# A change to a kernel

A Trainium2 kernel in raw Bass. Each change is traced through the code before it is run; then its result is given, and at the end why.

## The inputs

The reference program's inputs, by name, type and shape:

~~~text
x: float32 [16, 128, 256]
ctx_2048: float32 [16, 128, 256]
L0_attn_Wg: float32 [8, 256, 256]
L0_attn_Wd: float32 [8, 128, 256]
L0_attn_Ng: float32 [8, 256]
L0_attn_Nd: float32 [8, 128]
L0_attn_sWg: float32 [256, 256]
L0_attn_sWd: float32 [128, 256]
L0_attn_sNg: float32 [256]
L0_attn_sNd: float32 [128]
L0_attn_gate_norm_w: float32 [256]
L0_attn_W_gate: float32 [256, 8]
L0_attn_W_shared_gate: float32 [256, 1]
L0_xattn_theta_w: float32 [64, 128]
L0_xattn_theta_b: float32 [64]
L0_xattn_phi_w: float32 [64, 128]
L0_xattn_phi_b: float32 [64]
L0_xattn_g_w: float32 [64, 128]
L0_xattn_g_b: float32 [64]
L0_xattn_ln_gamma: float32 [64, 256]
L0_xattn_ln_beta: float32 [64, 256]
L0_xattn_out_w: float32 [128, 64]
L0_xattn_out_b: float32 [128]
L0_ffn_w1: float32 [1024, 256]
L0_ffn_w2: float32 [1024, 256]
L0_ffn_w3: float32 [256, 1024]
~~~

## The kernel

This version passes the check below. Parts that the changes do not touch are left out, as marked.

~~~python
from contextlib import ExitStack
import concourse.bass as bass
from concourse import mybir
ALU = mybir.AluOpType
ACT = mybir.ActivationFunctionType
AX = mybir.AxisListType
F32 = mybir.dt.float32
BF16 = mybir.dt.bfloat16
I32 = mybir.dt.int32
P = 128
MAGIC = 12582912.0
LN_EPS = 1e-5
BIT_EPS = 1e-8
RMS_EPS = 1e-6
LEAST = 1e-5
LEVELS = 127.0
# ... lines 17 to 19 left out
):
    NT, S, H = x.shape
# ... lines 22 to 24 left out
    I = sWd.shape[0]
    L = theta_wT.shape[1]
    F = w1T.shape[1]
# ... lines 28 to 35 left out
    KH = H // P
    G = 4
    SG = NT // G
    XG = ST // G
    HALF = F // 2
    FK = F // P
# ... lines 42 to 44 left out
    C_WG, C_WD, C_SG, C_SD, C_W = 0, E, 2 * E, 2 * E + 1, 2 * E + 2
    NCOL = 2 * E + 5
    with ExitStack() as stack:
# ... lines 48 to 51 left out
        bank = [stack.enter_context(nc.psum_tensor(f"bank{i}", [P, 512], F32)) for i in range(8)]
# ... lines 53 to 73 left out
        ident = sb("ident", [P, P])
# ... lines 75 to 86 left out
        minus_half = sb("minus_half", [P, 3 * NT])
        magic = sb("magic", [P, 2])
        inv_count = sb("inv_count", [P, NCOL])
        x_sb = sb("x_sb", [P, NT, H])
# ... lines 91 to 150 left out
        wmean = sb("wmean", [P, NCOL])
# ... lines 152 to 170 left out
        tst_act = sb("tst_act", [P, 2])
        act_chain = sem("act_chain")
# ... lines 173 to 175 left out
        up_q = [w_q[:, i, :].rearrange("p (k n) -> p k n", k=KH) for i in range(2)]
        down_q = w_q[:, 2, :].rearrange("p (k n) -> p k n", k=FK)
# ... lines 178 to 186 left out
        mean_all = work_region.take([P, P])
# ... lines 188 to 202 left out
        tstat = work_region.take([P, 2, 4])
# ... lines 204 to 207 left out
        fst = work_region.take([P, 2, 6])
        fmv = work_region.take([P, 2, 2])
        fx = work_region.take([P, 2, 10])
        fxc = work_region.take([P, 2, H])
        fqm = work_region.take([P, 2, H])
        fqT = work_region.take([P, 2, KH, P], BF16)
        fsg = work_region.take([P, 2, HALF])
        fh = work_region.take([P, 2, F])
        fu = work_region.take([P, 2, 12])
        ffn_abs = fh[:, 0, :].bitcast(BF16)
        fsq = work_region.take([P, 2, F], BF16)
        fhm = p_sb[:, 0].rearrange("p b k h -> p (b k h)")
        fhT = p_sb[:, 1].rearrange("p b k h -> p (b k h)")[:, 0:F // 2].bitcast(BF16)
        fo = pT_sb[:, 0]
# ... lines 222 to 260 left out
        ffn_chain, pauses = sem("ffn_chain"), sem("pauses")
# ... lines 262 to 273 left out
        NP = NT // 2
        class Chain:
            def __init__(self, eng, semaphore, per):
                self.eng, self.sem, self.per, self.base, self.k, self.fixed = eng, semaphore, per, 0, 0, 0
            def start(self, base=None):
                self.base, self.k = (self.fixed if base is None else base), 0
            def end(self):
                self.fixed += self.k
            def mark(self, ins):
                self.k += 1
                ins.then_inc(self.sem, 1)
                return self.k
            def wait(self, k):
                self.eng.wait_ge(self.sem, self.base + k)
            def pause(self):
                self.eng.sem_inc(pauses, 1)
# ... lines 290 to 317 stand in the diff
                    eng.wait_ge(out_done[q], 16 * (j // 2))
            else:
                eng.wait_ge(out_done[q], (j - q) * 8)
        def free(eng, semaphore, value):
            if not isinstance(value, int) or value > 0:
                eng.wait_ge(semaphore, value)
# ... lines 324 to 332 left out
        for i in range(3):
            jobs.append(([(w_f[:, i, :], C_W + i)], w_f[:, i, :], w_q[:, i, :]))
# ... lines 335 to 341 left out
        def _(sp):
            def by_tiles(c, ap):
                return ap[:, c * G * P:(c + 1) * G * P]
            for c in range(SG):
                sp.dma_start(x_sb[:, c * G:(c + 1) * G, :],
# ... lines 347 to 408 left out
        def _(pool):
            chained = [0]
            def link(ins):
                chained[0] += 1
                ins.then_inc(pool_chain, 1)
                pool.wait_ge(pool_chain, chained[0])
# ... lines 415 to 428 left out
            nc.gpsimd.iota(slot_at[:, :, :], [[P, ST], [-CAP, E]], base=0, channel_multiplier=1,
                           **kw).then_inc(const_pool, 1)
            nc.gpsimd.memset(minus_half[:, :], -0.5).then_inc(const_pool, 1)
            pool.wait_ge(const_pool, 9)
            for c in range(SG):
                pool.wait_ge(varg_done, 3 * (c + 1))
                nc.gpsimd.tensor_tensor(tsc[:, :, c * G:(c + 1) * G], varg[:, :, c * G:(c + 1) * G],
                                        minus_half[:, 0:3 * G].rearrange("p (a j) -> p a j", a=3),
                                        ALU.pow).then_inc(tsc_done, 1)
            pool.wait_ge(rows_out, 16)
            pool.wait_ge(slot_ready, 1)
            for tile in range(ST):
                nc.gpsimd.indirect_dma_start(
                    xg[:, tile, :], None, rows_dram,
                    bass.IndirectOffsetOnAxis(ap=slot_tok[:, tile:tile + 1], axis=0)).then_inc(xg_in[tile // G], 16)
            for n in range(NGR):
                pool.wait_ge(e_v, n + 1)
                nc.gpsimd.tensor_tensor(m2[:, n % 2, 2, :], m2[:, n % 2, 1, :], minus_half[:, 0:G],
                                        ALU.pow).then_inc(e_r, 1)
# ... lines 448 to 450 left out
            def gather(p):
                for j in (2 * p, 2 * p + 1):
                    for k in range(2):
                        nc.gpsimd.indirect_dma_start(
                            yg[:, k, j, :], None, y_dram,
                            bass.IndirectOffsetOnAxis(ap=tok_slot[:, k, j:j + 1], axis=0)).then_inc(yg_in[p], 16)
            gather(0)
# ... lines 458 to 464 stand in the diff
                    t = tst[:, last % 2]
                    nc.gpsimd.tensor_tensor(t[:, 8:10], t[:, 6:8], minus_half[:, 0:2], ALU.pow).then_inc(a_trstd, 1)
                if ahead is not None:
                    pool.wait_ge(a_var, ahead + 1)
                    v = bvar[:, ahead % 2]
                    nc.gpsimd.tensor_tensor(v[:, :, 1], v[:, :, 0], minus_half[:, 0:2], ALU.pow).then_inc(a_rstd, 1)
                if p + 3 < NP:
                    gather(p + 3)
                if here is not None:
                    pool.wait_ge(ctx_here[here % 2], 16 * (here // 2 + 1))
                    pool.wait_ge(a_xln, here + 1)
                    xp = x_sb[:, 2 * here:2 * here + 2, :]
                    nc.gpsimd.tensor_tensor(xp, xp, ctx_sb[:, here % 2], ALU.add).then_inc(a_res, 1)
# ... lines 478 to 493 stand in the diff
            def mark(ins):
                chained[0] += 1
                ins.then_inc(dve_chain, 1)
                return chained[0]
            def await_(count):
                dve.wait_ge(dve_chain, count)
            def link(ins):
                await_(mark(ins))
            nc.vector.memset(ones[:, :], 1.0).then_inc(const_dve, 1)
            nc.vector.memset(ones_bf[:, :], 1.0).then_inc(const_dve, 1)
            nc.vector.memset(magic[:, 0:1], MAGIC).then_inc(const_dve, 1)
            nc.vector.memset(magic[:, 1:2], -MAGIC).then_inc(const_dve, 1)
            link(nc.vector.memset(not_first[:, :, :], 1.0))
            nc.vector.memset(not_first[:, :, 0:1], 0.0).then_inc(const_dve, 1)
            for a, b, n in ((C_WG, C_WD, H * 2 * I), (C_WD, C_SG, I * H), (C_SG, C_SD, H * 2 * I),
                            (C_SD, C_W, I * H), (C_W, NCOL, F * H)):
                nc.vector.memset(inv_count[:, a:b], 1.0 / n).then_inc(const_dve, 1)
            dve.wait_ge(const_pool, 1)
            for dst, how in ((own_expert, "q (e h) -> q e h"), (own_row, "q (t r) -> q r t"),
                             (own_tile, "q (t r) -> q t r")):
                n = {"h": DH} if "h" in how else {"r": RT}
                nc.vector.tensor_reduce(dst[:, :], ident[0:Q, 0:Q].rearrange(how, **n), AX.X,
                                        ALU.add).then_inc(const_dve, 1)
            for c in range(SG):
                dve.wait_ge(x_in[c], 16)
                for j in range(c * G, c * G + G):
                    nc.vector.bn_stats(st[:, j, :], x_sb[:, j, :]).then_inc(st_done, 1)
                for j in range(c * G, c * G + G):
                    dve.wait_ge(st_done, j + 1)
                    nc.vector.bn_aggr(mv[:, j, :], st[:, j, :]).then_inc(mv_done, 1)
# ... lines 524 to 527 left out
                for a, eps in enumerate((BIT_EPS, RMS_EPS, None)):
                    mul, add = (1.0, LN_EPS) if eps is None else (1.0 + eps, LN_EPS * eps)
# ... lines 530 to 712 left out
            for n in range(NGR + 2):
                ahead, here, back, last = groups_at(n)
                if back is not None:
# ... lines 716 to 718 left out
                    up_rms = mark(nc.vector.tensor_tensor(u[:, 4, :], u[:, 2, :], s[:, 5, :], ALU.mult))
                if ahead is not None:
                    ahead_rows(ahead)
                if back is not None:
# ... lines 723 to 727 left out
                    inverse = mark(nc.vector.reciprocal(u[:, 7, :], u[:, 6, :]))
# ... lines 729 to 760 left out
                if here is not None:
# ... lines 762 to 766 left out
                    nc.vector.tensor_scalar(u[:, 1, :], u[:, 0, :], 1.0 / I, BIT_EPS, ALU.mult,
                                            ALU.add).then_inc(e_v, 1)
                for m in jobs_at.get(n - 1, ()):
                    clip_weights(m)
                if last is not None:
# ... lines 772 to 774 left out
                    for t in range(G):
# ... lines 776 to 778 left out
                        scale = m2[:, b, 8, t:t + 1]
                        if shared:
                            xt = x_sb[:, g * G + t, :]
                            nc.vector.scalar_tensor_tensor(out=xt, in0=src, scalar=scale, in1=xt, op0=ALU.mult,
                                                           op1=ALU.add).then_inc(e_out, 1)
                        else:
                            nc.vector.tensor_scalar(y_st[:, g % 2, t, :], src, scale, None,
                                                    ALU.mult).then_inc(e_out, 1)
# ... lines 787 to 793 stand in the diff
                    weight_scales(bank[1][:, H + 4:H + 7], C_W, NCOL)
                    dve.wait_ge(wmean_done, 2)
                    link(nc.vector.reciprocal(winv[:, C_W:NCOL], wmean[:, C_W:NCOL]))
                if p - 1 in FFN_JOB_AT:
                    clip_weights(FFN_JOB_AT[p - 1])
# ... lines 799 to 805 stand in the diff
                    for b in range(2):
                        nc.vector.scalar_tensor_tensor(out=tx[:, :, b, :], in0=tx[:, :, b, :], scalar=t[:, b:b + 1],
                                                       in1=gamma_sb[:, :, :], op0=ALU.subtract,
                                                       op1=ALU.mult).then_inc(a_h1, 1)
                if ahead is not None:
                    dve.wait_ge(y_here, ahead + 1)
                    for k in range(2):
                        for b in range(2):
# ... lines 814 to 816 left out
                            nc.vector.scalar_tensor_tensor(out=x_sb[:, j, :], in0=yg[:, k, j, :],
                                                           scalar=tok_w[:, k, j:j + 1], in1=x_sb[:, j, :],
                                                           op0=ALU.mult, op1=ALU.add).then_inc(a_x, 1)
                if last is not None:
# ... lines 821 to 823 left out
                    for b in range(2):
                        dve.wait_ge(a_h1, 2 * last + 1 + b)
                        nc.vector.scalar_tensor_tensor(out=h_sb[:, :, b, :], in0=tx[:, :, b, :],
                                                       scalar=t[:, 8 + b:9 + b], in1=beta_sb[:, :, :], op0=ALU.mult,
                                                       op1=ALU.add).then_inc(a_h2, 1)
                if back is not None:
                    dve.wait_ge(a_exp, 4 * back + 4)
                    nc.vector.reciprocal(rinv[:, back % 2], rsum[:, back % 2]).then_inc(a_rinv, 1)
# ... lines 832 to 852 left out
                if here is not None:
                    for b in range(2):
                        dve.wait_ge(a_s, 2 * here + 1 + b)
                        free(dve, a_exp, 4 * here)
                        nc.vector.tensor_reduce(nmax[:, b, :], bank[2 + b][:, :].rearrange("p (c s) -> p c s", c=KH),
                                                AX.X, ALU.max, negate=True).then_inc(a_max, 1)
# ... lines 859 to 867 left out
                if back is not None:
# ... lines 869 to 871 left out
                    nc.vector.tensor_reduce(tstat[:, back % 2, 0:2], tx.rearrange("p c b l -> p b c l"), AX.XY,
                                            ALU.add).then_inc(a_sum, 1)
# ... lines 874 to 879 left out
                if last is not None:
                    dve.wait_ge(a_wo, 2 * last + 2)
                    dve.wait_ge(a_res, last + 1)
# ... lines 883 to 972 stand in the diff
                nc.scalar.activation(abs_out[:, 0:n], src, ACT.Abs, accum_out=wsum[:, col:col + 1])\
                    .then_inc(wsum_done, 1)
                act.wait_ge(wsum_done, abs_sum.n + 1)
                abs_sum.n += 1
            abs_sum.n = 0
            def whole_rows(n):
                act.wait_ge(e_f1, 2 * n + 1)
                free(act, e_tps, 2 * (n - 1))
                for t in range(G):
                    nc.scalar.activation(qm[:, n % 2, t, :], xn[:, n % 2, t, :], ACT.Identity, bias=magic[:, 0:1],
                                         scale=m1[:, n % 2, 4, t:t + 1]).then_inc(e_qm, 1)
            def rows_transposed(n):
                free(act, e_up, n - 1)
                for i in range(2):
                    act.wait_ge(e_tps, 2 * n + 1 + i)
                    nc.scalar.activation(qT[:, n % 2, 2 * i:2 * i + 2].rearrange("p t k s -> p (t k s)"),
                                         bank[4 + i][:, :], ACT.Identity, bias=magic[:, 1:2]).then_inc(e_qT, 1)
            for c in range(SG):
                act.wait_ge(mean_done, c + 1)
                for j in range(c * G, c * G + G):
                    nc.scalar.activation(rows[:, j, 0:H], x_sb[:, j, :], ACT.Identity,
                                         bias=mean_off[:, j:j + 1]).then_inc(xc_done, 1)
# ... lines 995 to 1001 left out
            nc.scalar.activation(sig[:, 1, :], sig[:, 0, :], ACT.Exp, scale=-1.0).then_inc(sig_exp, 1)
# ... lines 1003 to 1018 left out
            for n in range(NGR + 2):
                ahead, here, back, _last = groups_at(n)
                begun = list(jobs_at.get(n, ()))
                if here is not None:
# ... lines 1023 to 1026 left out
                    for t in range(G):
                        nc.scalar.activation(sg[:, b, t, :], bank[0][:, t * I:(t + 1) * I], ACT.Silu,
                                             scale=m1[:, b, 5, t:t + 1]).then_inc(e_sg, 1)
                if back is not None:
# ... lines 1031 to 1033 left out
                    for t in range(G):
                        nc.scalar.activation(hm[:, b, t, :], hn[:, b, t, :], ACT.Identity, bias=magic[:, 0:1],
                                             scale=m2[:, b, 10, t:t + 1]).then_inc(e_hm, 1)
                if ahead is not None:
                    whole_rows(ahead)
                if here is not None:
                    b = here % 2
                    act.wait_ge(e_h, here + 1)
                    for t in range(G):
                        nc.scalar.activation(sq_out[:, b, t, :], hh[:, b, t, :], ACT.Square,
                                             accum_out=m2[:, b, 9, t:t + 1]).then_inc(e_sq, 1)
# ... lines 1045 to 1048 left out
                if back is not None:
                    b = back % 2
                    act.wait_ge(e_t2, back + 1)
                    free(act, e_dn, 2 * (back - 1))
                    nc.scalar.activation(hT[:, b].rearrange("p t i -> p (t i)"), bank[6][:, :], ACT.Identity,
                                         bias=magic[:, 1:2]).then_inc(e_hT, 1)
                for m in begun:
# ... lines 1056 to 1062 stand in the diff
                        act.wait_ge(a_pT, 2 * back + 1 + b)
                        free(act, a_tx, back)
                        nc.scalar.activation(pT_sb[:, b].rearrange("p c t -> p (c t)"), bank[4 + b][:, :],
                                             ACT.Copy).then_inc(a_pTsb, 1)
                if here is not None:
# ... lines 1068 to 1070 left out
                    nc.scalar.activation(th_sb[:, :], bank[0][:, 0:H], ACT.Identity,
                                         bias=abias[:, 0:1]).then_inc(a_thsb, 1)
                    nc.scalar.activation(ph_sb[:, :], bank[0][:, H:2 * H], ACT.Identity,
                                         bias=abias[:, 1:2]).then_inc(a_phsb, 1)
# ... lines 1075 to 1078 left out
                if p in FFN_ABS_AT:
                    i = FFN_ABS_AT[p]
                    act.wait_ge(fw_in, 48)
                    act.wait_ge(wsum_done, C_W + i)
                    nc.scalar.activation(ffn_abs[:, :], w_f[:, i, :], ACT.Abs,
                                         accum_out=wsum[:, C_W + i:C_W + i + 1]).then_inc(wsum_done, 1)
                if p in FFN_JOB_AT:
                    less_magic(FFN_JOB_AT[p])
                if here is not None:
                    for b in range(2):
# ... lines 1089 to 1091 left out
                        for c in range(KH):
                            nc.scalar.activation(p_sb[:, here % 2, b, c, :], bank[2 + b][:, c * H:(c + 1) * H],
                                                 ACT.Exp, bias=nmax[:, b, c:c + 1],
                                                 accum_out=rsum[:, here % 2, c, b:b + 1]).then_inc(a_exp, 1)
                if back is not None:
                    act.wait_ge(a_txsb, back + 1)
                    free(act, a_stps, back - 1)
                    for b in range(2):
                        free(act, a_sq, 2 * back + b)
                        nc.scalar.activation(tx_sq[:, :, :], tx_sb[:, back % 2, :, b, :], ACT.Square,
                                             accum_out=tstat[:, back % 2, 2 + b:3 + b]).then_inc(a_sq, 1)
                if ahead is not None:
                    act.wait_ge(a_nmr, ahead + 1)
                    free(act, a_g, ahead - 1)
                    for b in range(2):
                        v = bvar[:, ahead % 2, b]
# ... lines 1108 to 1156 stand in the diff
            pe.wait_ge(gw_ready, 3)
            pe.wait_ge(const_dve, 1)
            for k in range(KH):
# ... lines 1160 to 1162 left out
            for c in range(SG + 1):
# ... lines 1164 to 1171 left out
                if c >= 1:
                    pe.wait_ge(lgT_sb, c)
                    for j in range((c - 1) * G, c * G):
                        ins = nc.tensor.transpose(bank[2][:, j * (E + 1):(j + 1) * (E + 1)],
                                                  logits_T[:, j * P:(j + 1) * P], ident[0:E + 1, 0:E + 1])
# ... lines 1177 to 1213 left out
            for n in range(NGR + 2):
# ... lines 1215 to 1250 left out
                if back is not None:
                    free(pe, e_hT, back)
                    for t in range(G):
                        pe.wait_ge(e_hm, G * back + t + 1)
                        ins = nc.tensor.transpose(bank[6][:, t * P:(t + 1) * P], hm[:, back % 2, t, :], ident[:, :])
# ... lines 1256 to 1268 stand in the diff
                        for c in range(KH):
                            for d in range(KH):
                                ins = nc.tensor.transpose(bank[4 + b][:, d * H + c * P:d * H + (c + 1) * P],
                                                          p_sb[:, back % 2, b, c, d * P:(d + 1) * P], ident[:, :])
# ... lines 1273 to 1324 left out
                if last is not None:
                    pe.wait_ge(a_hTsb, last + 1)
                    free(pe, a_xout, last)
# ... lines 1328 to 1332 left out
                                         start=True, stop=True).then_inc(a_wo, 1)
                if back is not None:
                    pe.wait_ge(a_sum, back + 1)
# ... lines 1336 to 1380 stand in the diff
        'L0_xattn_ln_gamma', 'L0_xattn_ln_beta', 'L0_xattn_out_w', 'L0_xattn_out_b', 'L0_ffn_w1', 'L0_ffn_w2',
        'L0_ffn_w3']
_TRANSPOSED = {'L0_xattn_theta_w', 'L0_xattn_phi_w', 'L0_xattn_g_w', 'L0_xattn_ln_gamma', 'L0_xattn_ln_beta',
# ... lines 1384 to 1410 left out
~~~

## The check

Each version is built for the chip and then run in the instruction-level simulator with its race detector on. The run must end, and the outputs must be finite and agree with the reference within bounds. A version can fail by a data race, a semaphore race, a deadlock, NaN or inf, wrong values, a read of memory that it has not written, or a refusal by the build. The simulator fills memory that was never written with NaN and refuses most reads of bytes that still belong to an earlier tile.

## Change 1, to the kernel above

~~~diff
--- before.py
+++ after.py
@@ -290,28 +290,30 @@
             def link(self, ins):
                 self.mark(ins)
                 self.eng.wait_ge(self.sem, self.base + self.k)
-        def steps(eng, step, n, chain=None):
-            def straight(j):
-                if chain:
-                    chain.start()
-                step(j, j % 2, *(0 <= i < n for i in (j + 1, j, j - 1, j - 2)))
-                if chain:
-                    chain.end()
-            for j in range(-1, 4):
-                straight(j)
-            with eng.Fori(0, (n - 6) // 2) as i:
+        def ffn_straight(step, j, chain=None):
+            if chain:
+                chain.start()
+            step(j, j % 2, *(0 <= i < NT for i in (j + 1, j, j - 1, j - 2)))
+            if chain:
+                chain.end()
+        def ffn_rest(eng, step, chain=None):
+            for j in range(1, 4):
+                ffn_straight(step, j, chain)
+            with eng.Fori(0, (NT - 6) // 2) as i:
                 for u in range(2):
                     if chain:
                         chain.start(chain.fixed + chain.per * (2 * i + u))
                     step(2 * i + 4 + u, u, True, True, True, True)
                     assert not chain or chain.k == chain.per, chain.k
             if chain:
-                chain.fixed += chain.per * (n - 6)
-            for j in range(n - 2, n + 2):
-                straight(j)
+                chain.fixed += chain.per * (NT - 6)
+            for j in range(NT - 2, NT + 2):
+                ffn_straight(step, j, chain)
         AW = 6 + 3 + 4
         def pairs_at(p):
             return [i if 0 <= i < NP else None for i in (p + 1, p, p - 1, p - 2)]
+        def mixed_stats(p):
+            return bank[5][:, 0:4] if p == NP - 1 else bank[1][:, H:H + 4]
         def out_free(eng, j, q):
             if isinstance(j, int):
                 if j >= 2:
@@ -458,7 +460,18 @@
             gather(1)
             pool.wait_ge(yg_in[0], 64)
             pool.sem_inc(y_here, 1)
+            def ffn_step(j, q, ahead, here, back, last):
+                if ahead:
+                    pool.wait_ge(f_var, j + 2)
+                    nc.gpsimd.tensor_tensor(fx[:, 1 - q, 1:2], fx[:, 1 - q, 0:1], minus_half[:, 0:1],
+                                            ALU.pow).then_inc(f_c, 1)
+                if here:
+                    pool.wait_ge(f_v, j + 1)
+                    nc.gpsimd.tensor_tensor(fu[:, q, 4:5], fu[:, q, 3:4], minus_half[:, 0:1],
+                                            ALU.pow).then_inc(f_r, 1)
             for p in range(-1, NP + 2):
+                if p >= NP:
+                    ffn_straight(ffn_step, p - NP - 1)
                 ahead, here, _back, last = pairs_at(p)
                 if last is not None:
                     pool.wait_ge(a_tvar, last + 1)
@@ -478,16 +491,7 @@
                 if p + 2 < NP:
                     pool.wait_ge(yg_in[p + 2], 64)
                     pool.sem_inc(y_here, 1)
-            def step(j, q, ahead, here, back, last):
-                if ahead:
-                    pool.wait_ge(f_var, j + 2)
-                    nc.gpsimd.tensor_tensor(fx[:, 1 - q, 1:2], fx[:, 1 - q, 0:1], minus_half[:, 0:1],
-                                            ALU.pow).then_inc(f_c, 1)
-                if here:
-                    pool.wait_ge(f_v, j + 1)
-                    nc.gpsimd.tensor_tensor(fu[:, q, 4:5], fu[:, q, 3:4], minus_half[:, 0:1],
-                                            ALU.pow).then_inc(f_r, 1)
-            steps(pool, step, NT)
+            ffn_rest(pool, ffn_step)
         @block.vector
         def _(dve):
             chained = [0]
@@ -787,7 +791,93 @@
             nc.vector.memset(mean_all[:, :], 1.0 / (L * H)).then_inc(const_dve, 1)
             dve.wait_ge(choice_ready, 2)
             dve.wait_ge(aw_in, 16 * AW)
+            chain = Chain(dve, ffn_chain, 13)
+            def ffn_step(j, q, ahead, here, back, last):
+                link = chain.link
+                r = 1 - q
+                def hidden(i):
+                    dve.wait_ge(f_sg, 2 * j + 1 + i)
+                    nc.vector.tensor_tensor(fh[:, q, i * HALF:(i + 1) * HALF], bank[2 * i + 1][:, :], fsg[:, i, :],
+                                            ALU.mult).then_inc(f_h, 1)
+                if ahead:
+                    xt = x_sb[:, bass.ds(j + 1, 1), :].rearrange("p a h -> p (a h)")
+                    f = fx[:, r, :]
+                    if isinstance(j, int):
+                        dve.wait_ge(a_xout, min((j + 1) // 2 + 1, NP) if j < 1 else NP)
+                    stats = chain.mark(nc.vector.bn_stats(fst[:, r, :], xt))
+                if back:
+                    u = fu[:, r, :]
+                    dve.wait_ge(f_r, j)
+                    up_rms = chain.mark(nc.vector.tensor_scalar(u[:, 5:6], u[:, 4:5], fx[:, r, 6:7], None, ALU.mult))
+                if ahead:
+                    chain.wait(stats)
+                    chain.pause()
+                    mean = chain.mark(nc.vector.bn_aggr(fmv[:, r, :], fst[:, r, :]))
+                if back:
+                    chain.wait(up_rms)
+                    dve.wait_ge(f_amax, j)
+                    greatest = chain.mark(nc.vector.tensor_scalar(u[:, 6:7], u[:, 1:2], u[:, 5:6], LEAST, ALU.mult,
+                                                                  ALU.max))
+                if ahead:
+                    chain.wait(mean)
+                    nc.vector.tensor_scalar(f[:, 0:1], fmv[:, r, 1:2], 1.0 + RMS_EPS, LN_EPS * RMS_EPS, ALU.mult,
+                                            ALU.add).then_inc(f_var, 1)
+                    free(dve, f_qm, j)
+                    centred = chain.mark(nc.vector.tensor_scalar(fxc[:, r, :], xt, fmv[:, r, 0:1], None,
+                                                                 ALU.subtract))
+                if back:
+                    chain.wait(greatest)
+                    inverse = chain.mark(nc.vector.reciprocal(u[:, 7:8], u[:, 6:7]))
+                    chain.mark(nc.vector.tensor_scalar(u[:, 9:10], u[:, 6:7], 1.0 / LEVELS,
+                                                       wmean[:, C_W + 2:C_W + 3], ALU.mult, ALU.mult))
+                    chain.wait(inverse)
+                    nc.vector.tensor_scalar(u[:, 8:9], u[:, 7:8], LEVELS, u[:, 5:6], ALU.mult,
+                                            ALU.mult).then_inc(f_f2, 1)
+                if ahead:
+                    chain.wait(centred)
+                    most = chain.mark(nc.vector.tensor_reduce(f[:, 2:3], fxc[:, r, :], AX.X, ALU.max,
+                                                              apply_absolute_value=True))
+                if here:
+                    hidden(0)
+                if ahead:
+                    chain.wait(most)
+                    dve.wait_ge(f_c, j + 2)
+                    scaled = chain.mark(nc.vector.tensor_scalar(f[:, 3:4], f[:, 2:3], f[:, 1:2], LEAST, ALU.mult,
+                                                                ALU.max))
+                    chain.wait(scaled)
+                    inverse = chain.mark(nc.vector.reciprocal(f[:, 4:5], f[:, 3:4]))
+                    nc.vector.tensor_scalar(f[:, 5:6], f[:, 3:4], 1.0 / LEVELS, wmean[:, C_W:C_W + 1], ALU.mult,
+                                            ALU.mult).then_inc(f_a, 1)
+                    up_scale = chain.mark(nc.vector.tensor_scalar(f[:, 6:7], f[:, 3:4], 1.0 / LEVELS,
+                                                                  wmean[:, C_W + 1:C_W + 2], ALU.mult, ALU.mult))
+                    chain.wait(inverse)
+                    nc.vector.tensor_scalar(f[:, 7:8], f[:, 4:5], LEVELS, f[:, 1:2], ALU.mult,
+                                            ALU.mult).then_inc(f_f1, 1)
+                    chain.wait(up_scale)
+                    chain.mark(nc.vector.tensor_tensor(f[:, 8:9], f[:, 6:7], f[:, 6:7], ALU.mult))
+                if here:
+                    hidden(1)
+                if here:
+                    u = fu[:, q, :]
+                    dve.wait_ge(f_h, 2 * j + 2)
+                    nc.vector.tensor_reduce(u[:, 1:2], fh[:, q, :], AX.X, ALU.max,
+                                            apply_absolute_value=True).then_inc(f_amax, 1)
+                if here:
+                    u = fu[:, q, :]
+                    dve.wait_ge(f_sq, j + 1)
+                    link(nc.vector.tensor_scalar(u[:, 2:3], u[:, 0:1], fx[:, q, 8:9], None, ALU.mult))
+                    nc.vector.tensor_scalar(u[:, 3:4], u[:, 2:3], 1.0 / F, RMS_EPS, ALU.mult,
+                                            ALU.add).then_inc(f_v, 1)
+                if last:
+                    dve.wait_ge(ffn_chain, chain.base + chain.k)
+                    dve.wait_ge(f_down, j - 1)
+                    xt = x_sb[:, bass.ds(j - 2, 1), :].rearrange("p a h -> p (a h)")
+                    out_free(dve, j - 2, q)
+                    nc.vector.scalar_tensor_tensor(out=fo[:, q, :], in0=bank[7][:, 0:H], scalar=fu[:, q, 9:10],
+                                                   in1=xt, op0=ALU.mult, op1=ALU.add).then_inc(f_o, 1)
             for p in range(-1, NP + 2):
+                if p >= NP:
+                    ffn_straight(ffn_step, p - NP - 1, chain)
                 ahead, here, back, last = pairs_at(p)
                 if p == max(FFN_ABS_AT) + 1:
                     dve.wait_ge(fwtot_ps, 1)
@@ -799,7 +889,7 @@
                 if last is not None:
                     t, tx = tst[:, last % 2], tx_sb[:, last % 2]
                     dve.wait_ge(a_stps, last + 1)
-                    link(nc.vector.tensor_copy(t[:, 0:4], bank[1][:, H:H + 4]))
+                    link(nc.vector.tensor_copy(t[:, 0:4], mixed_stats(last)))
                     link(nc.vector.tensor_tensor(t[:, 4:6], t[:, 0:2], t[:, 0:2], ALU.mult))
                     nc.vector.scalar_tensor_tensor(out=t[:, 6:8], in0=t[:, 2:4], scalar=LN_EPS, in1=t[:, 4:6],
                                                    op0=ALU.add, op1=ALU.subtract).then_inc(a_tvar, 1)
@@ -883,90 +973,7 @@
                     xp = x_sb[:, last * 2:last * 2 + 2, :].rearrange("p b h -> p (b h)")
                     nc.vector.scalar_tensor_tensor(out=xp, in0=bank[7][:, :], scalar=abias[:, 2:3], in1=xp,
                                                    op0=ALU.add, op1=ALU.add).then_inc(a_xout, 1)
-            chain = Chain(dve, ffn_chain, 13)
-            def step(j, q, ahead, here, back, last):
-                link = chain.link
-                r = 1 - q
-                def hidden(i):
-                    dve.wait_ge(f_sg, 2 * j + 1 + i)
-                    nc.vector.tensor_tensor(fh[:, q, i * HALF:(i + 1) * HALF], bank[2 * i + 1][:, :], fsg[:, i, :],
-                                            ALU.mult).then_inc(f_h, 1)
-                if ahead:
-                    xt = x_sb[:, bass.ds(j + 1, 1), :].rearrange("p a h -> p (a h)")
-                    f = fx[:, r, :]
-                    stats = chain.mark(nc.vector.bn_stats(fst[:, r, :], xt))
-                if back:
-                    u = fu[:, r, :]
-                    dve.wait_ge(f_r, j)
-                    up_rms = chain.mark(nc.vector.tensor_scalar(u[:, 5:6], u[:, 4:5], fx[:, r, 6:7], None, ALU.mult))
-                if ahead:
-                    chain.wait(stats)
-                    chain.pause()
-                    mean = chain.mark(nc.vector.bn_aggr(fmv[:, r, :], fst[:, r, :]))
-                if back:
-                    chain.wait(up_rms)
-                    dve.wait_ge(f_amax, j)
-                    greatest = chain.mark(nc.vector.tensor_scalar(u[:, 6:7], u[:, 1:2], u[:, 5:6], LEAST, ALU.mult,
-                                                                  ALU.max))
-                if ahead:
-                    chain.wait(mean)
-                    nc.vector.tensor_scalar(f[:, 0:1], fmv[:, r, 1:2], 1.0 + RMS_EPS, LN_EPS * RMS_EPS, ALU.mult,
-                                            ALU.add).then_inc(f_var, 1)
-                    free(dve, f_qm, j)
-                    centred = chain.mark(nc.vector.tensor_scalar(fxc[:, r, :], xt, fmv[:, r, 0:1], None,
-                                                                 ALU.subtract))
-                if back:
-                    chain.wait(greatest)
-                    inverse = chain.mark(nc.vector.reciprocal(u[:, 7:8], u[:, 6:7]))
-                    chain.mark(nc.vector.tensor_scalar(u[:, 9:10], u[:, 6:7], 1.0 / LEVELS,
-                                                       wmean[:, C_W + 2:C_W + 3], ALU.mult, ALU.mult))
-                    chain.wait(inverse)
-                    nc.vector.tensor_scalar(u[:, 8:9], u[:, 7:8], LEVELS, u[:, 5:6], ALU.mult,
-                                            ALU.mult).then_inc(f_f2, 1)
-                if ahead:
-                    chain.wait(centred)
-                    most = chain.mark(nc.vector.tensor_reduce(f[:, 2:3], fxc[:, r, :], AX.X, ALU.max,
-                                                              apply_absolute_value=True))
-                if here:
-                    hidden(0)
-                if ahead:
-                    chain.wait(most)
-                    dve.wait_ge(f_c, j + 2)
-                    scaled = chain.mark(nc.vector.tensor_scalar(f[:, 3:4], f[:, 2:3], f[:, 1:2], LEAST, ALU.mult,
-                                                                ALU.max))
-                    chain.wait(scaled)
-                    inverse = chain.mark(nc.vector.reciprocal(f[:, 4:5], f[:, 3:4]))
-                    nc.vector.tensor_scalar(f[:, 5:6], f[:, 3:4], 1.0 / LEVELS, wmean[:, C_W:C_W + 1], ALU.mult,
-                                            ALU.mult).then_inc(f_a, 1)
-                    up_scale = chain.mark(nc.vector.tensor_scalar(f[:, 6:7], f[:, 3:4], 1.0 / LEVELS,
-                                                                  wmean[:, C_W + 1:C_W + 2], ALU.mult, ALU.mult))
-                    chain.wait(inverse)
-                    nc.vector.tensor_scalar(f[:, 7:8], f[:, 4:5], LEVELS, f[:, 1:2], ALU.mult,
-                                            ALU.mult).then_inc(f_f1, 1)
-                    chain.wait(up_scale)
-                    chain.mark(nc.vector.tensor_tensor(f[:, 8:9], f[:, 6:7], f[:, 6:7], ALU.mult))
-                if here:
-                    hidden(1)
-                if here:
-                    u = fu[:, q, :]
-                    dve.wait_ge(f_h, 2 * j + 2)
-                    nc.vector.tensor_reduce(u[:, 1:2], fh[:, q, :], AX.X, ALU.max,
-                                            apply_absolute_value=True).then_inc(f_amax, 1)
-                if here:
-                    u = fu[:, q, :]
-                    dve.wait_ge(f_sq, j + 1)
-                    link(nc.vector.tensor_scalar(u[:, 2:3], u[:, 0:1], fx[:, q, 8:9], None, ALU.mult))
-                    nc.vector.tensor_scalar(u[:, 3:4], u[:, 2:3], 1.0 / F, RMS_EPS, ALU.mult,
-                                            ALU.add).then_inc(f_v, 1)
-                if last:
-                    dve.wait_ge(ffn_chain, chain.base + chain.k)
-                    dve.wait_ge(f_down, j - 1)
-                    xt = x_sb[:, bass.ds(j - 2, 1), :].rearrange("p a h -> p (a h)")
-                    out_free(dve, j - 2, q)
-                    nc.vector.scalar_tensor_tensor(out=fo[:, q, :], in0=bank[7][:, 0:H], scalar=fu[:, q, 9:10],
-                                                   in1=xt, op0=ALU.mult, op1=ALU.add).then_inc(f_o, 1)
-            dve.wait_ge(a_xout, NP)
-            steps(dve, step, NT, chain)
+            ffn_rest(dve, ffn_step, chain)
         @block.scalar
         def _(act):
             def abs_sum(src, col, n):
@@ -1056,7 +1063,50 @@
                     less_magic(m)
             nc.scalar.activation(tst_act[:, 0:1], magic[:, 0:1], ACT.Exp, scale=0.0).then_inc(act_chain, 1)
             act.wait_ge(aw_in, 16 * AW)
+            def ffn_step(j, q, ahead, here, back, last):
+                r = 1 - q
+                def gate(i):
+                    act.wait_ge(f_a, j + 1)
+                    act.wait_ge(f_up, 2 * j + 1 + i)
+                    free(act, f_h, 2 * j - 1 + i)
+                    nc.scalar.activation(fsg[:, i, :], bank[2 * i][:, :], ACT.Silu,
+                                         scale=fx[:, q, 5:6]).then_inc(f_sg, 1)
+                def whole_hidden(i):
+                    if i == 0:
+                        act.wait_ge(f_t3, j)
+                        free(act, f_down, j - 1)
+                    nc.scalar.activation(fhT[:, i * HALF:(i + 1) * HALF], bank[5 + i][:, :], ACT.Identity,
+                                         bias=magic[:, 1:2]).then_inc(f_hT, 1)
+                if here:
+                    gate(0)
+                if here:
+                    gate(1)
+                if back:
+                    act.wait_ge(f_f2, j)
+                    free(act, f_t3, j - 1)
+                    nc.scalar.activation(fhm[:, :], fh[:, r, :], ACT.Identity, bias=magic[:, 0:1],
+                                         scale=fu[:, r, 8:9]).then_inc(f_hm, 1)
+                if ahead:
+                    act.wait_ge(f_f1, j + 2)
+                    free(act, f_t1, j)
+                    nc.scalar.activation(fqm[:, r, :], fxc[:, r, :], ACT.Identity, bias=magic[:, 0:1],
+                                         scale=fx[:, r, 7:8]).then_inc(f_qm, 1)
+                if here:
+                    act.wait_ge(f_h, 2 * j + 2)
+                    nc.scalar.activation(fsq[:, q, :], fh[:, q, :], ACT.Square,
+                                         accum_out=fu[:, q, 0:1]).then_inc(f_sq, 1)
+                if ahead:
+                    act.wait_ge(f_t1, j + 2)
+                    free(act, f_up, 2 * j)
+                    nc.scalar.activation(fqT[:, r].rearrange("p k t -> p (k t)"), bank[4][:, 0:H], ACT.Identity,
+                                         bias=magic[:, 1:2]).then_inc(f_qT, 1)
+                if back:
+                    whole_hidden(0)
+                if back:
+                    whole_hidden(1)
             for p in range(-1, NP + 2):
+                if p >= NP:
+                    ffn_straight(ffn_step, p - NP - 1)
                 ahead, here, back, last = pairs_at(p)
                 if back is not None:
                     for b in range(2):
@@ -1108,49 +1158,7 @@
                         ins = nc.scalar.activation(xln[:, ahead % 2, b, :], x_sb[:, ahead * 2 + b, :], ACT.Identity,
                                                    bias=v[:, 2:3], scale=v[:, 1:2])
                     ins.then_inc(a_xln, 1)
-            nc.scalar.activation(tst_act[:, 1:2], magic[:, 0:1], ACT.Silu, scale=0.0).then_inc(act_chain, 1)
-            def step(j, q, ahead, here, back, last):
-                r = 1 - q
-                def gate(i):
-                    act.wait_ge(f_a, j + 1)
-                    act.wait_ge(f_up, 2 * j + 1 + i)
-                    free(act, f_h, 2 * j - 1 + i)
-                    nc.scalar.activation(fsg[:, i, :], bank[2 * i][:, :], ACT.Silu,
-                                         scale=fx[:, q, 5:6]).then_inc(f_sg, 1)
-                def whole_hidden(i):
-                    if i == 0:
-                        act.wait_ge(f_t3, j)
-                        free(act, f_down, j - 1)
-                    nc.scalar.activation(fhT[:, i * HALF:(i + 1) * HALF], bank[5 + i][:, :], ACT.Identity,
-                                         bias=magic[:, 1:2]).then_inc(f_hT, 1)
-                if here:
-                    gate(0)
-                if here:
-                    gate(1)
-                if back:
-                    act.wait_ge(f_f2, j)
-                    free(act, f_t3, j - 1)
-                    nc.scalar.activation(fhm[:, :], fh[:, r, :], ACT.Identity, bias=magic[:, 0:1],
-                                         scale=fu[:, r, 8:9]).then_inc(f_hm, 1)
-                if ahead:
-                    act.wait_ge(f_f1, j + 2)
-                    free(act, f_t1, j)
-                    nc.scalar.activation(fqm[:, r, :], fxc[:, r, :], ACT.Identity, bias=magic[:, 0:1],
-                                         scale=fx[:, r, 7:8]).then_inc(f_qm, 1)
-                if here:
-                    act.wait_ge(f_h, 2 * j + 2)
-                    nc.scalar.activation(fsq[:, q, :], fh[:, q, :], ACT.Square,
-                                         accum_out=fu[:, q, 0:1]).then_inc(f_sq, 1)
-                if ahead:
-                    act.wait_ge(f_t1, j + 2)
-                    free(act, f_up, 2 * j)
-                    nc.scalar.activation(fqT[:, r].rearrange("p k t -> p (k t)"), bank[4][:, 0:H], ACT.Identity,
-                                         bias=magic[:, 1:2]).then_inc(f_qT, 1)
-                if back:
-                    whole_hidden(0)
-                if back:
-                    whole_hidden(1)
-            steps(act, step, NT)
+            ffn_rest(act, ffn_step)
         @block.tensor
         def _(pe):
             pe.wait_ge(const_pool, 1)
@@ -1256,13 +1264,53 @@
                     ins.then_inc(e_t2, 1)
             pe.wait_ge(const_dve, 15)
             pe.wait_ge(aw_in, 16 * AW)
+            def ffn_step(j, q, ahead, here, back, last):
+                r = 1 - q
+                def up(i):
+                    pe.wait_ge(f_qT, j + 1)
+                    free(pe, f_h, 2 * j - 1 + i)
+                    for u in range(2):
+                        for k in range(KH):
+                            ins = nc.tensor.matmul(bank[2 * i + u][:, :], fqT[:, q, k, :],
+                                                   up_q[u][:, k, i * HALF:(i + 1) * HALF], start=(k == 0),
+                                                   stop=(k == KH - 1))
+                    ins.then_inc(f_up, 1)
+                if here:
+                    up(0)
+                if here:
+                    up(1)
+                if last:
+                    pe.wait_ge(f_hT, 2 * (j - 1))
+                    free(pe, f_o, j - 2)
+                    for k in range(FK):
+                        ins = nc.tensor.matmul(bank[7][:, 0:H], fhT[:, k * P:(k + 1) * P], down_q[:, k, :],
+                                               start=(k == 0), stop=(k == FK - 1))
+                    ins.then_inc(f_down, 1)
+                if back:
+                    pe.wait_ge(f_hm, j)
+                    free(pe, f_hT, 2 * (j - 1))
+                    for k in range(FK):
+                        ins = nc.tensor.transpose(bank[5 + k // 4][:, (k % 4) * P:(k % 4 + 1) * P],
+                                                  fhm[:, k * P:(k + 1) * P], ident[:, :])
+                    ins.then_inc(f_t3, 1)
+                if ahead:
+                    pe.wait_ge(f_qm, j + 2)
+                    free(pe, f_qT, j + 1)
+                    for k in range(KH):
+                        ins = nc.tensor.transpose(bank[4][:, k * P:(k + 1) * P], fqm[:, r, k * P:(k + 1) * P],
+                                                  ident[:, :])
+                    ins.then_inc(f_t1, 1)
             for p in range(-1, NP + 2):
+                if p >= NP:
+                    ffn_straight(ffn_step, p - NP - 1)
                 _ahead, here, back, last = pairs_at(p)
                 if p == max(FFN_ABS_AT) + 1:
                     pe.wait_ge(wsum_done, NCOL)
                     nc.tensor.matmul(bank[1][:, H + 4:H + 7], ones[:, :], wsum[:, C_W:NCOL], start=True,
                                      stop=True).then_inc(fwtot_ps, 1)
                 if back is not None:
+                    if back == NP - 1:
+                        pe.wait_ge(f_qT, 1)
                     for b in range(2):
                         pe.wait_ge(a_exp, 4 * back + 2 * b + 2)
                         free(pe, a_pTsb, 2 * back - 1 + b)
@@ -1336,45 +1384,9 @@
                     pe.wait_ge(a_sq, 2 * back + 2)
                     if here is not None:
                         pe.wait_ge(a_gsb, here + 1)
-                    nc.tensor.matmul(bank[1][:, H:H + 4], mean_all[:, :], tstat[:, back % 2, :], start=True,
+                    nc.tensor.matmul(mixed_stats(back), mean_all[:, :], tstat[:, back % 2, :], start=True,
                                      stop=True).then_inc(a_stps, 1)
-            def step(j, q, ahead, here, back, last):
-                r = 1 - q
-                def up(i):
-                    pe.wait_ge(f_qT, j + 1)
-                    free(pe, f_h, 2 * j - 1 + i)
-                    for u in range(2):
-                        for k in range(KH):
-                            ins = nc.tensor.matmul(bank[2 * i + u][:, :], fqT[:, q, k, :],
-                                                   up_q[u][:, k, i * HALF:(i + 1) * HALF], start=(k == 0),
-                                                   stop=(k == KH - 1))
-                    ins.then_inc(f_up, 1)
-                if here:
-                    up(0)
-                if here:
-                    up(1)
-                if last:
-                    pe.wait_ge(f_hT, 2 * (j - 1))
-                    free(pe, f_o, j - 2)
-                    for k in range(FK):
-                        ins = nc.tensor.matmul(bank[7][:, 0:H], fhT[:, k * P:(k + 1) * P], down_q[:, k, :],
-                                               start=(k == 0), stop=(k == FK - 1))
-                    ins.then_inc(f_down, 1)
-                if back:
-                    pe.wait_ge(f_hm, j)
-                    free(pe, f_hT, 2 * (j - 1))
-                    for k in range(FK):
-                        ins = nc.tensor.transpose(bank[5 + k // 4][:, (k % 4) * P:(k % 4 + 1) * P],
-                                                  fhm[:, k * P:(k + 1) * P], ident[:, :])
-                    ins.then_inc(f_t3, 1)
-                if ahead:
-                    pe.wait_ge(f_qm, j + 2)
-                    free(pe, f_qT, j + 1)
-                    for k in range(KH):
-                        ins = nc.tensor.transpose(bank[4][:, k * P:(k + 1) * P], fqm[:, r, k * P:(k + 1) * P],
-                                                  ident[:, :])
-                    ins.then_inc(f_t1, 1)
-            steps(pe, step, NT)
+            ffn_rest(pe, ffn_step)
 _INS = ['x', 'ctx_2048', 'L0_attn_Wg', 'L0_attn_Wd', 'L0_attn_Ng', 'L0_attn_Nd', 'L0_attn_sWg', 'L0_attn_sWd',
         'L0_attn_sNg', 'L0_attn_sNd', 'L0_attn_gate_norm_w', 'L0_attn_W_gate', 'L0_attn_W_shared_gate',
         'L0_xattn_theta_w', 'L0_xattn_theta_b', 'L0_xattn_phi_w', 'L0_xattn_phi_b', 'L0_xattn_g_w', 'L0_xattn_g_b',
~~~

### Trace

1. Hunks in diff order.
 - `steps` splits into `ffn_straight` (one step) and `ffn_rest` (j = 1..3, the Fori, NT-2..NT+1). `mixed_stats(p)` gives `bank[5][:, 0:4]` for pair NP-1, else `bank[1][:, H:H + 4]`.
 - Pool: `ffn_step` moves above the pair loop; `if p >= NP: ffn_straight(ffn_step, p - NP - 1)` is added (f_var, f_c, f_v, f_r).
 - DVE: the same move, with `chain`; `dve.wait_ge(a_xout, NP)` becomes a wait inside `ahead`; the statistics copy reads `mixed_stats(last)`.
 - ACT: the same move; the Silu warm-up on `tst_act[:, 1:2]` goes.
 - PE: the same move; new `pe.wait_ge(f_qT, 1)` when `back == NP - 1`; the statistics matmul writes `mixed_stats(back)`.

2. Step sequence. At p = NP the call is j = -1: q = 1, r = 0, flags (j+1, j, j-1, j-2) = (0, -1, -2, -3), so only `ahead`. At p = NP+1, j = 0: q = 0, r = 1, `ahead` and `here`. Then `ffn_rest` runs 1, 2, 3, the Fori from 4 to NT-3, and NT-2..NT+1. Each j is done once, as before. Does `Chain` stay consistent? `start()` takes `base = fixed`, `end()` adds k. Step -1 marks stats, mean, centred, most, scaled, inverse, up_scale and the square: 8. The xattn code between the steps uses `dve_chain`, not `ffn_chain`, so the next base is 8. The Fori base `fixed + per * (2 * i + u)` is untouched. The counts hold.

3. x_sb rows. Step -1 reads tile 0, step 0 reads tile 1; `min((j + 1) // 2 + 1, NP)` gives 1 both times, and `a_xout` = 1 is the final write of pair 0, which holds tiles 0 and 1. At j = 1 the wait is NP, before tile 2 is read; later symbolic steps follow it on the same queue. Are other writers of pair 0 alive? Pool's `a_res` add for pair 0 is awaited by `dve.wait_ge(a_res, last + 1)` before that final write. Closed.

4. Deadlock at p = NP. Each engine puts step -1 first. DVE waits a_xout 1 (own, done), emits f_var 1; Pool raises f_c 1; DVE emits f_f1 1; ACT makes fqm, f_qm 1; PE transposes into bank[4], f_t1 1; ACT copies, f_qT 1; PE's `pe.wait_ge(f_qT, 1)` passes. ACT's order in its step is fqm, then fqT, before its `a_pT` wait, so PE does not need anything ACT holds back. For Pool to arrive it must finish p = NP-1, whose printed waits (a_tvar NP-2, a_xln NP) are met by DVE at p = NP-1 and ACT at p = NP-2. No cycle.

5. Deadlock at p = NP+1, step 0. PE: up(0), up(1) need f_qT 1, `free(pe, f_h, -1)` and `free(pe, f_h, 0)` issue nothing. ACT: gates need f_a 1 and f_up 1, 2. DVE: hidden(0) needs f_sg 1, then f_c 2 from Pool (f_var 2 is already emitted), f_f1 2, hidden(1), f_amax, f_sq 1 from ACT. ACT makes fqm (f_f1 2), fsq (f_h 2), then fqT (f_t1 2 from PE, which waited f_qm 2 and f_qT 1). Pool's f_v 1 comes from DVE's tail. Nothing waits on a pair-NP-1 value that stands later in any queue. No cycle.

6. Bank 4 at p = NP. Step -1 writes `bank[4][:, 0:H]`. Has ACT's copy of pair NP-2 from bank 4 ended? PE waits f_qm 1; that ACT instruction is queued after the copies of p = NP-1, and the Trainium skill's PSUM page says ScalarE's queue is strict FIFO. PE's next transposes into bank 4 for pair NP-1 wait f_qT 1, that is, ACT's read of the FFN transposes. Step 0 writes bank 4 again: PE waits f_qm 2, and ACT queues that instruction after its two copies of pair NP-1. Closed by these.

7. Banks 0 to 3 at step 0. `up` writes the four whole banks without any f_h wait.
 - Banks 2 and 3: scores of pair NP-1 are read by the Exp; PE waited `a_exp, 4 * back + 2 * b + 2` = 4NP at p = NP. The DVE maximum precedes the Exp, since it makes `nmax`.
 - Bank 0: theta and phi reads precede the scores that use th_sb and ph_sb.
 - Bank 1, columns 0:H: `pe.wait_ge(a_gsb, here + 1)` at p = NP-1 gives NP.
 - Bank 1, columns H:H+4: pair NP-2's statistics are read by DVE at p = NP in the copy. PE at p = NP waits `a_hTsb, last + 1` = NP-1, which comes after h_sb, after a_trstd, after a_tvar, after that copy. Closed.
 - Pair NP-1's statistics would have stood in bank 1 unread at step 0; `mixed_stats` puts them in bank 5.

8. Bank 5 for pair NP-1. Written by PE at p = NP after its own transposes into bank 5. Has ACT read those? `a_sq` 2NP is awaited just before the matmul, and ACT queues the Square after its pTsb copies. The FIFO closes it. Writer and reader choose the same bank: `mixed_stats(back)` with back = NP-1 at p = NP, `mixed_stats(last)` with last = NP-1 at p = NP+1. Next writer of bank 5: `back` at j = 1, after PE's `a_hTsb, NP`, hence after the DVE copy. The Trainium skill's PSUM page says first_mm clears bits only over the written bank and quadrants; no open group shares bank 5. Closed.

9. Bank 7 and aliases. The first down matmul is at j = 2; f_hT 2 depends on f_f2, queued on DVE after the j = 1 wait for a_xout NP, so pair NP-1's read of bank 7 is over. `fhm` and `fhT` alias p_sb, `fo` aliases pT_sb: steps -1 and 0 have neither `back` nor `last`, so none is written inside the pair loop. At j = 1 ACT writes fhm having waited a_pT for pair NP-1, after which p_sb is dead. fo is first written at j = 2, after everything of pair NP-1. Closed.

10. Other scratch. fh[:, 0] also serves as `ffn_abs`; the last Abs reaches PE's `wsum_done, NCOL`, then `fwtot_ps`, then DVE, long before hidden(0). fst, fx, fxc, fqm, fqT are taken after tstat. Lines 204 to 207 are left out, so a reset of the region there cannot be excluded; fh from the same run of takes already lives during the pair loop as ffn_abs, which speaks against one.

11. Weights. PE's step 0 reads w_q. DVE's clip stands at p-1 in FFN_JOB_AT. If a clip fell at p = NP it would still stand before DVE's `a_sum` NP, which PE awaits at p = NP. Only a job at p = NP or later would break this; the table is left out, and with three weights that is unlikely. The scale `wmean[:, C_W]` is final at `max(FFN_ABS_AT) + 1`.

12. Removed Silu warm-up. It wrote `tst_act[:, 1:2]`, which no printed line reads; the Trainium skill's ScalarE page says the compiler places a table load before each activation that needs one. No Exp follows step 0: `here` is None from p = NP. Only time is affected.

13. The remaining gap: at p = NP+1 pair NP-1 still transposes h into a bank whose lines (1273 to 1324) are left out. If that were bank 0 to 4 it would meet step 0's data; the move of the statistics alone implies another bank, but no printed line proves it.

14. Weighing: every printed access closes. The riskiest is step 0's whole-bank write of bank 1, closed by `pe.wait_ge(a_hTsb, last + 1)` together with `mixed_stats`. The residual risk is an unseen bank, which would show as a data race. The forecast is a pass.

Verdict before the run: it passes the check (chance of passing: 75 in 100).

### Result

The version passed the check.

## Why change 1 passed

A near version failed with a data race:

~~~text
PsumBankConflict: PSUM bank conflict (core 0): Activation READ(bank4) and the earlier PE WRITE(bank4) both use PSUM bank 4, partitions 0-31, and nothing orders them: the earlier instruction is PE instruction #536 and engine Activation is only synchronized with PE instructions through #532.
Prior Instruction I-3588 :  PE Matmult out=[dt.float32@bank4_set+384:[[512, 128], [1, 128]]] in=[dt.float32@ident_set:[[128, 128], [1, 128]], dt.float32@work_region_set+4992:[[18176, 128], [1, 128]]] start_tensor_calc=True stop_tensor_calc=True is_transpose=True tile_size=(128, 128) tile_position=(0, 0)  update:S[a_pT]++1
[cut]
~~~

From that version to this one:

~~~diff
--- before.py
+++ after.py
@@ -1310,4 +1310,6 @@
                                      stop=True).then_inc(fwtot_ps, 1)
                 if back is not None:
+                    if back == NP - 1:
+                        pe.wait_ge(f_qT, 1)
                     for b in range(2):
                         pe.wait_ge(a_exp, 4 * back + 2 * b + 2)
~~~

The place that breaks most easily is bank 4 at `p = NP`. PE's FFN step j = -1 writes `bank[4][:, k * P:(k + 1) * P]`, and ACT reads it back with `bank[4][:, 0:H]` after waiting only on `f_t1`. PE then goes straight on to pair NP-1's attention transposes into `bank[4 + b]`. For b = 0 their old guard, `free(pe, a_pTsb, 2 * back - 1 + b)`, asks for 2NP-3. Pair NP-2's copy already gives that, so it says nothing of the FFN read. `pe.wait_ge(f_qT, 1)` makes PE wait for that read.

The near version lacks exactly this wait. Its message names an Activation read of bank 4 and PE #536, which updates `a_pT` at `bank4_set+384`. With H = 256 and P = 128 that is `d * H + c * P` for d = c = 1, the last of four transposes for b = 0. Activation was ordered only through #532, likely the last step -1 transpose, so the reader is likely the `fqT` copy.

The rule is in the message, and the Trainium skill's PSUM page agrees: two engines must be ordered on one bank and quadrant. Before the change FFN steps began after the whole pair loop. Without the wait a chip could raise `PSUM_COLLISION` (not run).

The trace in hindsight. The forecast was right. Step 6 decided it: it named the `f_qT` wait as what parts the FFN read of bank 4 from pair NP-1's transposes. Step 4 lists Pool's "printed waits (a_tvar NP-2, a_xln NP)" at p = NP-1; the printed `ctx_here[here % 2]` wait, for 16 * ((NP-1) // 2 + 1), is missing from it. The other numbers recount correctly: 8 marks, `a_exp` 4NP, `a_sq` 2NP, `a_hTsb` NP-1 then NP. Step 14 ranked bank 1 as the riskiest; the near run failed at bank 4. Steps 10, 11 and 13 rested on left-out lines (a region reset, the job table, the bank for h); for this check the pass settles all three.

To carry over. When work of a later phase is moved into an earlier phase's loop, check each PSUM bank both phases use: a wait on the earlier phase's own copy counter does not cover the moved phase's read of that bank when a copy queued before that read already gives the count.
